# A change to a kernel

A Trainium2 kernel in raw Bass. Each change is traced through the code before it is run; then its result is given, and at the end why.

## The inputs

The reference program's inputs, by name, type and shape:

~~~text
x: float32 [64, 128, 128]
ctx_1024: float32 [64, 77, 128]
L0_attn_W_dq: float32 [128, 32]
L0_attn_W_uq: float32 [32, 128]
L0_attn_W_dkv: float32 [128, 32]
L0_attn_W_uk: float32 [32, 128]
L0_attn_W_uv: float32 [32, 128]
L0_attn_W_o: float32 [128, 128]
L0_xattn_ln_gamma: float32 [128]
L0_xattn_ln_beta: float32 [128]
L0_xattn_w_q: float32 [128, 1024]
L0_xattn_w_kv: float32 [128, 2048]
L0_xattn_w_out: float32 [1024, 128]
L0_xattn_b_out: float32 [128]
L0_xattn_gate: float32 [1]
L0_ffn_Wg: float32 [8, 128]
L0_ffn_W1: float32 [8, 352, 128]
L0_ffn_W2: float32 [8, 352, 128]
L0_ffn_W3: float32 [8, 128, 352]
L1_attn_Wq: float32 [128, 128]
L1_attn_Wk: float32 [128, 128]
L1_attn_Wv: float32 [128, 128]
L1_attn_Wo: float32 [128, 128]
L1_attn_bo: float32 [128]
L1_xattn_Wq: float32 [128, 128]
L1_xattn_bq: float32 [128]
L1_xattn_Wk: float32 [128, 128]
L1_xattn_bk: float32 [128]
L1_xattn_Wv: float32 [128, 128]
L1_xattn_bv: float32 [128]
L1_xattn_Wo: float32 [128, 128]
L1_xattn_bo: float32 [128]
L1_xattn_w1: float32 [64, 3]
L1_xattn_b1: float32 [64]
L1_xattn_w2: float32 [64, 64]
L1_xattn_b2: float32 [64]
L1_xattn_w3: float32 [1, 64]
L1_xattn_b3: float32 [1]
L1_ffn_router_w: float32 [128, 4]
L1_ffn_router_b: float32 [4]
L1_ffn_load_balancer: float32 [4]
L1_ffn_sw_w1: float32 [128, 512]
L1_ffn_sw_w3: float32 [128, 512]
L1_ffn_sw_w2: float32 [512, 128]
L1_ffn_me_eq_w: float32 [128, 128]
L1_ffn_me_eq_b: float32 [128]
L1_ffn_me_wv: float32 [128, 128]
L1_ffn_me_bv: float32 [128]
L1_ffn_me_wo: float32 [128, 128]
L1_ffn_me_bo: float32 [128]
L1_ffn_me_c1w: float32 [128, 256]
L1_ffn_me_c1b: float32 [256]
L1_ffn_me_c2w: float32 [256, 128]
L1_ffn_me_c2b: float32 [128]
L1_ffn_ce_syn_w: float32 [128, 128]
L1_ffn_ce_syn_b: float32 [128]
L1_ffn_ce_wv: float32 [128, 128]
L1_ffn_ce_bv: float32 [128]
L1_ffn_ce_wo: float32 [128, 128]
L1_ffn_ce_bo: float32 [128]
L1_ffn_ce_n1g: float32 [128]
L1_ffn_ce_n1b: float32 [128]
L1_ffn_ce_f1w: float32 [128, 256]
L1_ffn_ce_f1b: float32 [256]
L1_ffn_ce_f2w: float32 [256, 128]
L1_ffn_ce_f2b: float32 [128]
L1_ffn_ce_n2g: float32 [128]
L1_ffn_ce_n2b: float32 [128]
L1_ffn_ce_gen_w: float32 [128, 128]
L1_ffn_ce_gen_b: float32 [128]
L1_ffn_ml_w1: float32 [128, 512]
L1_ffn_ml_b1: float32 [512]
L1_ffn_ml_w2: float32 [512, 128]
L1_ffn_ml_b2: float32 [128]
~~~

## The kernel

This version passes the check below. Parts that the changes do not touch are left out, as marked.

~~~python
from contextlib import ExitStack
import numpy as np
import concourse.bass as bass
import concourse.mybir as mybir
F32 = mybir.dt.float32
F32R = mybir.dt.float32r
BF16 = mybir.dt.bfloat16
I32 = mybir.dt.int32
ALU = mybir.AluOpType
ACT = mybir.ActivationFunctionType
AX = mybir.AxisListType
P = 128
D = 128
HEADS = 16
HD = 8
GROUPS = 4
GROUP = 4
STRIP = 32
EPS = 1e-5
# ... lines 20 to 28 left out
    def step(self, lag):
        if self.fixed and not 0 <= self.t - lag < self.steps:
            return None
        return self.t - lag, (self.odd - lag) % self.ring
def run_slots(eng, slot, steps, lag, unroll=UNROLL):
    ring = max(unroll, UNROLL)
    first = min(-(-(lag + 2) // unroll) * unroll, steps)
    last = steps - (steps - first) % unroll
# ... lines 37 to 44 left out
def wait(eng, sem, value):
    if not (isinstance(value, int) and value <= 0):
        eng.wait_ge(sem, value)
# ... lines 48 to 52 left out
    def sb(name, shape, dt=F32):
        return ctx.enter_context(c.nc.sbuf_tensor(f"{stage}_{name}", shape, dt))
# ... lines 55 to 57 left out
    def sem(name):
        sems.append(c.nc.alloc_semaphore(name=f"{stage}_{name}"))
        return sems[-1]
# ... lines 61 to 66 left out
def norm_scalars(c, second, shift=False):
    nc = c.nc
    ctx, sb, ps, sem = stage_scope(c)
    with ctx:
        dif, var, vpe, root, rec, t1, t2 = (sb(n, [P, c.B]) for n in ("dif", "var", "vpe", "root", "rec", "t1", "t2"))
# ... lines 72 to 74 left out
        me, mo, ve, vo = (c.stats[:, :, k] for k in (1, 4, 2, 5))
        @block.vector
        def _(dve):
# ... lines 78 to 82 left out
            def rsqrt(out, x, k):
                nc.vector.tensor_copy(vpe[:, :], x).then_inc(var_ready, 1)
# ... lines 85 to 111 left out
        def _(act):
            for k in range(2 if second else 1):
                act.wait_ge(var_ready, k + 1)
                nc.scalar.activation(root[:, :], vpe[:, :], ACT.Sqrt).then_inc(root_ready, 1)
def load_inputs(c, keep):
    nc = c.nc
    ctx, sb, ps, sem = stage_scope(c)
# ... lines 119 to 144 left out
def self_attention(c, scale):
    nc, B = c.nc, c.B
    ctx, sb, ps, sem = stage_scope(c)
    with ctx:
# ... lines 149 to 157 left out
        part = sb("part", [P, 2, HEADS], BF16)
# ... lines 159 to 175 left out
        TURN, PROJECT, SCORE, SHIFT, WEIGH, VALUE, LAST, OUT = 1, 2, 3, 4, 5, 6, 7, 8
# ... lines 177 to 182 left out
        def _(pe):
# ... lines 184 to 186 left out
            def scores(at):
                s, u = at
                for g in range(GROUPS):
                    wait(pe, exp_done, (s + SCORE - WEIGH - 1) * GROUPS + g + 1)
# ... lines 191 to 198 left out
            def opened(sl, at):
                s, u = at
                last = GROUPS * upto(sl, s + WEIGH - SCORE + 1)
                for g in range(GROUPS):
                    pe.wait_ge(max_done, last - GROUPS + g + 1)
# ... lines 204 to 217 left out
            def slot(sl):
                projected = sl.step(PROJECT)
# ... lines 220 to 226 left out
                if projected:
# ... lines 228 to 230 left out
                    project(projected, c.a0_q).then_inc(q_ps, 1)
# ... lines 232 to 252 left out
                if at := sl.step(TURN):
# ... lines 254 to 256 left out
                    wait(pe, x_done, s + TURN - LAST)
# ... lines 258 to 260 left out
                if at := sl.step(LAST):
                    s, u = at
                    pe.wait_ge(o_ready, s + 1)
                    wait(pe, xT_ready, upto(sl, s + LAST - TURN + 1))
                    wait(pe, x_done, s)
                    nc.tensor.transpose(ps_oT, o[:, u % 2, :], c.ident[:, :]).then_inc(oT_ps, 1)
                if projected:
                    s, u = projected
                    pe.wait_ge(q_ready, s + 1)
                    project(projected, c.a0_k).then_inc(k_ps, 1)
                    wait(pe, xT_ready, upto(sl, s + PROJECT - TURN + 1))
                    wait(pe, oT_ready, s + PROJECT - LAST + 1)
# ... lines 273 to 285 left out
        def _(act):
# ... lines 287 to 295 left out
            def slot(sl):
                weighed, projected = sl.step(WEIGH), sl.step(PROJECT)
                if projected:
                    s, u = projected
# ... lines 300 to 315 left out
                if at := sl.step(LAST):
# ... lines 317 to 322 left out
                if projected:
                    s, u = projected
# ... lines 325 to 330 left out
                if projected:
                    s, u = projected
# ... lines 333 to 337 left out
                if at := sl.step(0):
                    s, u = at
                    wait(act, xT_ps, s - 1)
                    nc.scalar.activation(xn[:, u % 2, :], c.x[:, s, :], ACT.Identity, scale=c.rstd[:, bass.ds(s, 1)],
                                         bias=c.shift[:, bass.ds(s, 1)]).then_inc(xn_ready, 1)
            run_slots(act, slot, B, LAG)
        @block.sync
        def _(sp):
# ... lines 346 to 351 left out
            wide = c.f0_y.rearrange("(p r) d -> p r d", p=P)
            each = 17
            for n in range(CLEARS):
                sp.wait_ge(x_done, 2 * n + 1)
                sp.dma_start(wide[:, n * each:n * each + each, :],
# ... lines 357 to 363 left out
        def _(dve):
# ... lines 365 to 379 left out
            def slot(sl):
                scored, projected = sl.step(SCORE), sl.step(PROJECT)
# ... lines 382 to 387 left out
                if projected:
                    wait(dve, shift_ready, projected[0] - 3)
                    parts(projected, 0, q, q_signed, q_ready)
# ... lines 391 to 396 left out
                if scored:
# ... lines 398 to 401 left out
                    for n in range(2):
                        nc.vector.tensor_copy(part[:, n, :], left).then_inc(own, 1)
                        dve.wait_ge(own, 4 * s + 2 * n + 1)
                        nc.vector.tensor_copy(pad[:, u % 2, :, :, 3 * HD + n], strips(part[:, n, :]))
                        nc.vector.tensor_tensor(rest[:, n, :], left, part[:, n, :], ALU.subtract).then_inc(own, 1)
# ... lines 407 to 409 left out
                if at := sl.step(OUT):
                    s, u = at
                    dve.wait_ge(x_done, s + 1)
                    nc.vector.bn_stats(c.stats[:, s, :], c.x[:, s, :])
                if projected:
                    wait(dve, sT_ps, projected[0] - 3)
                    parts(projected, 1, k, k_signed, k_ready)
# ... lines 417 to 427 left out
def wide_weights(c):
    nc = c.nc
    ctx, sb, ps, sem = stage_scope(c)
    with ctx:
        bank = [ps(f"bank{n}") for n in range(4)]
# ... lines 433 to 457 left out
        def _(dve):
# ... lines 459 to 462 left out
            nc.vector.tensor_tensor(c.x0_v[1][:, :], c.w["x0_v"][:, :], c.x0_v[0][:, :].bitcast(F32), ALU.subtract).then_inc(done, 1)
            for n in range(4):
                dve.wait_ge(a_hi, n + 1)
                nc.vector.tensor_tensor(heads(c.x0_a[1], n), bank[n][:, :].rearrange("p (h d) -> p h d", h=4),
                                        heads(c.x0_a[0], n).bitcast(F32), ALU.subtract).then_inc(a_lo, 1)
            dve.wait_ge(a_lo, 4)
def cross_attention_wide(c):
    nc, B = c.nc, c.B
    K = c.keys
    DH = 64
    PAIRS = HEADS // 2
    BATCHES = 4
    BODY = 2 * BATCHES
    W = 4 * K
    ctx, sb, ps, sem = stage_scope(c)
    with ctx:
# ... lines 479 to 486 left out
        top = sb("top", [P, HEADS])
        z, rz = sb("z", [P, HEADS]), sb("rz", [P, HEADS])
        p = sb("p", [P, 2, GROUPS, GROUP, K])
# ... lines 490 to 497 stand in the diff
        mask = sb("mask", [P, 2 * BATCHES - 1, EXPERTS], BF16)
        lead, row = sb("lead", [P, BATCHES]), sb("row", [P, 2, BATCHES])
        where = sb("where", [P, 2, 2, BATCHES], mybir.dt.uint32)
# ... lines 501 to 506 left out
        names = ("xn_ready", "xT_ps", "xT_ready", "x_hi_ready", "x_lo_ready", "made_one", "raw_ready", "keys_hi_ready", "keys_lo_ready", "u_ps", "u_hi_ready",
                 "u_ready", "cx_raw_ready", "cx_hi_ready", "cx_lo_ready", "v_ps", "v_ready", "s_ps", "max_done", "d_ready",
                 "exp_done", "z_done", "rz_done", "p_ready", "pT_ps", "pT_ready", "o_ps", "oT_ready", "y_ps", "x_done", "biased")
        (xn_ready, xT_ps, xT_ready, x_hi_ready, x_lo_ready, made_one, raw_ready, keys_hi_ready, keys_lo_ready, u_ps, u_hi_ready,
# ... lines 511 to 519 stand in the diff
        ROUTE, RANK, PLACE, SCATTER = 11, 15, 16, 17
        LAG = SCATTER
        def products(out, left, right, ready):
            nc.tensor.matmul(out, left[0], right[0], start=True, stop=False)
            nc.tensor.matmul(out, left[0], right[1], start=False, stop=False)
            nc.tensor.matmul(out, left[1], right[0], start=False, stop=True).then_inc(ready, 1)
        def made(part, u, n):
            t = uu[part]
            return t[:, :, u % 4, n, :] if u // 4 == 0 else t[:, u % 4, :, n, :]
        def used(part, u, g):
            t = uu[part]
            return t[:, u % 4, g, :, :] if u // 4 == 0 else t[:, g, u % 4, :, :]
        @block.tensor
        def _(pe):
            def scores(at):
                s, u = at
                pe.wait_ge(x_lo_ready, s + 1)
                pe.wait_ge(u_ready, 4 * (s - u % 4 + 4))
                for g in range(GROUPS):
                    wait(pe, pT_ready, 4 * (s + SCORE - WEIGH - 1) + g + 1)
                    products(ps_s[:, g, 0:W], [t[:, u % 2, :] for t in x_part], [used(i, u, g) for i in range(2)], s_ps)
            def projected(at, some):
                s, u = at
                pe.wait_ge(keys_lo_ready, s - u % 4 + 4)
                for n in some:
                    if n < 2 and not (sl_fixed(at) and s <= WEIGH):
                        pe.wait_ge(v_ready, 2 * (s - WEIGH - 1) + n + 1)
                    else:
                        wait(pe, u_ready, 4 * s + n - 1)
                    products(ps_u[n % 2][:, 0:W], [t[:, 4 * (u % 4) + n, :] for t in c.x0_a], [t[:, u // 4, :, :] for t in keys], u_ps)
            def sl_fixed(at):
                return isinstance(at[0], int)
            def outputs(at, half):
                s, u = at
                if half == 0:
                    pe.wait_ge(pT_ready, (s + 1) * 4)
                    pe.wait_ge(v_ready, 2 * (s + 1))
                wait(pe, oT_ready, 2 * s + half)
                for n in range(PAIRS // 2):
                    for odd in range(2):
                        h = half * PAIRS + 2 * n + odd
# ... lines 561 to 563 left out
            def transposes(at, groups):
                s, u = at
                for g in groups:
                    if g == 0:
                        pe.wait_ge(p_ready, s + 1)
                        scored = s + WEIGH - SCORE + 1
                        pe.wait_ge(d_ready, min(scored, B) if sl_fixed(at) else scored)
# ... lines 571 to 574 left out
            def values(at, half):
                s, u = at
                pe.wait_ge(cx_lo_ready, s + 1)
                done = 4 * (s + WEIGH + 1) - 1 + half
                pe.wait_ge(u_ready, min(done, 4 * B) if sl_fixed(at) else done)
                wait(pe, v_ready, 2 * (s - 1) + half + 1)
                products(ps_u[half][0:K, :], [t[:, u % 2, :] for t in cx], [t[:, half * 512:half * 512 + 512] for t in c.x0_v], v_ps)
            def slot(sl):
                spread, valued = sl.step(WEIGH), sl.step(VALUE)
                if at := sl.step(SCORE):
                    scores(at)
                if at := sl.step(0):
                    projected(at, (0, 1))
                if at := sl.step(ROUTE + 1):
# ... lines 589 to 596 left out
                if at := sl.step(LAST):
                    s, u = at
                    wait(pe, r_ready, s + LAST - ROUTE)
                    pe.wait_ge(oT_ready, 2 * (s + 1))
                    turned = s + LAST - TURN
# ... lines 602 to 608 left out
                if at := sl.step(0):
                    projected(at, (2, 3))
# ... lines 611 to 615 left out
                if at := sl.step(TURN):
# ... lines 617 to 619 left out
                    wait(pe, x_done, s + TURN - LAST + 1)
                    nc.tensor.transpose(ps_x, xn[:, u % 2, :], c.ident[:, :]).then_inc(xT_ps, 1)
                if at := sl.step(ROUTE):
                    s, u = at
                    pe.wait_ge(xr_ready, s + 1)
                    wait(pe, rT_ready, s)
                    wait(pe, r_ready, s)
                    wait(pe, x_done, min(s + ROUTE - LAST + 1, B) if sl.fixed else s + ROUTE - LAST + 1)
                    nc.tensor.transpose(ps_rT, xr[:, u, :], c.ident[:, :]).then_inc(rT_ps, 1)
                if (at := sl.step(PLACE)) and at[1] % BATCHES == 0:
                    s, u = at
                    ranked = s + PLACE - ROUTE
# ... lines 632 to 642 left out
        def _(act):
            def projected(at, some):
                s, u = at
                for n in some:
                    act.wait_ge(u_ps, 4 * s + n + 1)
                    nc.scalar.activation(made(0, u, n), ps_u[n % 2][:, 0:W].rearrange("p (b k) -> p b k", b=BATCHES),
                                         ACT.Copy).then_inc(u_hi_ready, 1)
            def outputs(at, half):
                s, u = at
                act.wait_ge(o_ps, 2 * s + half + 1)
                if half == 0:
                    wait(act, y_ps, s - 1)
                nc.scalar.activation(oT[:, u % 2, 4 * half:4 * half + 4, :], ps_o[:, :].rearrange("p (n q) -> p n q", n=4),
# ... lines 656 to 664 left out
            def values(at, half):
                s, u = at
                act.wait_ge(v_ps, 2 * s + half + 1)
                wait(act, o_ps, 2 * (s - 1))
                nc.scalar.activation(v[:, u % 2, half * 512:half * 512 + 512], ps_u[half][0:K, :], ACT.Copy).then_inc(v_ready, 1)
            def slot(sl):
                spread, valued = sl.step(WEIGH), sl.step(VALUE)
                if at := sl.step(0):
                    projected(at, (0, 1))
                if at := sl.step(ROUTE + 1):
# ... lines 675 to 681 left out
                if at := sl.step(SCORE):
                    s, u = at
                    act.wait_ge(d_ready, s + 1)
# ... lines 685 to 687 left out
                if at := sl.step(0):
                    projected(at, (2, 3))
# ... lines 690 to 694 left out
                if at := sl.step(ROUTE):
# ... lines 696 to 704 left out
                if at := sl.step(ROUTE):
# ... lines 706 to 708 left out
                if (at := sl.step(PLACE)) and at[1] % BATCHES == 0:
                    wait(act, pos_read, at[0])
                    nc.scalar.activation(ranks[:, :, :], ps_rank, ACT.Copy).then_inc(pos_ready, BATCHES)
# ... lines 712 to 719 stand in the diff
                    if u % 4 == 0:
                        wait(pool, u_ps, 4 * (s - 4))
                        nc.gpsimd.tensor_copy(raw[:, u // 4, :, :], c.ctx[:, bass.ds(s, BATCHES), :]).then_inc(raw_ready, 4)
# ... lines 723 to 726 left out
                        nc.gpsimd.tensor_tensor(lo, raw[:, u // 4, :, :], hi.bitcast(F32), ALU.subtract).then_inc(keys_lo_ready, 4)
                if at := sl.step(WEIGH):
# ... lines 729 to 731 left out
                    wide = p[:, u % 2, :, :, :].rearrange("p g j k -> p (g j) k")
                    nc.gpsimd.tensor_tensor(wide, wide, rz[:, :].unsqueeze(2).broadcast_to([P, HEADS, K]), ALU.mult).then_inc(p_ready, 1)
# ... lines 734 to 738 left out
                    nc.gpsimd.tensor_tensor(lo, cx_raw[:, u % 2, :], hi.bitcast(F32), ALU.subtract).then_inc(cx_lo_ready, 1)
                if at := sl.step(SPLIT):
                    s, u = at
                    pool.wait_ge(xT_ready, s + 1)
                    wait(pool, s_ps, 4 * (s - 1))
                    hi, lo = (t[:, u % 2, :] for t in x_part)
# ... lines 745 to 750 stand in the diff
                if at := sl.step(TURN):
                    s, u = at
                    pool.wait_ge(xn_ready, s + 1)
                    nc.gpsimd.tensor_tensor(c.x[:, s, :], c.x[:, s, :], c.x0_b[:, :], ALU.add).then_inc(biased, 1)
                if leaving:
                    s, u = leaving
                    for n in range(2):
# ... lines 758 to 763 stand in the diff
        @block.vector
        def _(dve):
            def projected(at, some):
                s, u = at
                for n in some:
                    dve.wait_ge(u_hi_ready, 4 * s + n + 1)
                    nc.vector.tensor_tensor(made(1, u, n), ps_u[n % 2][:, 0:W].rearrange("p (b k) -> p b k", b=BATCHES),
                                            made(0, u, n).bitcast(F32), ALU.subtract).then_inc(u_ready, 1)
            nc.vector.memset(mask[:, 0:BATCHES - 1, :], 0.0)
            nc.vector.tensor_copy(c.f0_count[:, 0:EXPERTS], c.w["x0_region"][:, :]).then_inc(opened, 1)
            dve.wait_ge(opened, 1)
            def chained(sem, each, s):
                n = [0]
                def after(ins):
                    n[0] += BATCHES
# ... lines 779 to 807 stand in the diff
                dve.wait_ge(r_ready, s + BATCHES)
                order = c.w["x0_order"][:, :].unsqueeze(1).broadcast_to(tall)
                def best(score, chosen, value):
                    after(nc.vector.tensor_reduce(value, score, AX.X, ALU.max))
# ... lines 812 to 815 left out
                best(sc[:, u // BATCHES, :, :], top1, c.f0_weight[:, 0, bass.ds(s, BATCHES)])
                after(nc.vector.scalar_tensor_tensor(out=rest[:, :, :], in0=top1[:, :, :], scalar=MASKED, in1=sc[:, u // BATCHES, :, :],
                                                     op0=ALU.mult, op1=ALU.add))
                best(rest[:, :, :], top2, c.f0_weight[:, 1, bass.ds(s, BATCHES)])
                wait(dve, pos_ps, s)
                nc.vector.tensor_tensor(mask[:, BATCHES - 1:, :], top1[:, :, :], top2[:, :, :], ALU.add).then_inc(mask_ready, BATCHES)
            def place(at):
                s, u = at
                after = chained(pos_read, 1, s)
                counted = [c.f0_count[:, bass.ds(2 * s + EXPERTS * n, EXPERTS)] for n in range(2)]
# ... lines 826 to 828 left out
                after = chained(placed_own, 2, s)
                nc.vector.tensor_tensor(eq[:, :, :], top1[:, :, :], pos[:, :, :], ALU.mult)
                after(nc.vector.tensor_tensor(pr[:, :, :], top2[:, :, :], pos[:, :, :], ALU.mult))
                nc.vector.tensor_reduce(row[:, 0, :], eq[:, :, :], AX.X, ALU.add)
                after(nc.vector.tensor_reduce(row[:, 1, :], pr[:, :, :], AX.X, ALU.add))
# ... lines 834 to 844 stand in the diff
                    wait(dve, p_ready, s)
                    nc.vector.tensor_reduce(z[:, :], p[:, u % 2, :, :, :].rearrange("p g j k -> p (g j) k"), AX.X,
                                            ALU.add).then_inc(z_done, 1)
                    dve.wait_ge(z_done, s + 1)
                    nc.vector.reciprocal(rz[:, :], z[:, :]).then_inc(rz_done, 1)
                if at := sl.step(SCORE):
                    s, u = at
                    dve.wait_ge(s_ps, 4 * (s + 1))
                    wait(dve, pT_ps, 4 * (s - 1))
# ... lines 854 to 864 stand in the diff
                    dve.wait_ge(biased, s + 1)
                    nc.vector.tensor_tensor(c.x[:, s, :], c.x[:, s, :], ps_y, ALU.add).then_inc(x_done, 1)
                    dve.wait_ge(x_done, s + 1)
                    nc.vector.bn_stats(c.stats[:, s, :], c.x[:, s, :]).then_inc(stats_done, 1)
                if at := sl.step(0):
                    projected(at, (2, 3))
                if at := sl.step(NORM):
                    s, u = at
# ... lines 873 to 880 stand in the diff
                    place(at)
            run_slots(dve, slot, B, LAG, BODY)
def top_two(c, dve, own, base, score, sel, gt, ge, rank, tri, out):
    nc = c.nc
    T, E = score.shape[1], score.shape[2]
# ... lines 886 to 899 left out
def sparse_experts(c):
    nc, B = c.nc, c.B
    E, H = EXPERTS, 352
    EACH = 4
    LISTS = B // EACH
    ALL = 2 * B + E - 1
    RING = 8
    HALF = 12582912.0
    ctx, sb, ps, sem = stage_scope(c)
    with ctx:
# ... lines 910 to 923 left out
        past, part = sb("past", [P, 2, LISTS * E]), sb("part", [P, 2, 2, LISTS * E])
# ... lines 925 to 946 left out
        UP, TURN, DOWN = 2, 3, 4
        xr, yr = c.f0_x, c.f0_y
# ... lines 949 to 954 left out
        def _(sp):
# ... lines 956 to 961 left out
            for b in range(ALL + DOWN + 1):
                if b < ALL:
# ... lines 964 to 966 left out
                    sp.dma_start(xin[:, b % 4, :], xr[bass.ds(row, P), :]).then_inc(got_in[b % 4], 16)
                o = b - DOWN - 1
                if o >= 0:
# ... lines 970 to 972 left out
                    sp.dma_start(yr[bass.ds(row, P), :], yo[:, o % 4, :]).then_inc(sent[o % 4], 16)
        @block.tensor
        def _(pe):
# ... lines 976 to 984 left out
            for t in range(ALL + DOWN):
                if 0 <= (b := t - UP) < ALL:
                    up = nc.values_load(at_up[0:1, b:b + 1], engines=[pe.engine], min_val=0, max_val=(E - 1) * H,
                                        skip_runtime_bounds_check_because="the expert's number is 0 to 7 before it is scaled")
                    pe.wait_ge(hi_ready, b + 1)
                    pe.wait_ge(lo_ready, b + 1)
                    for w, bank, taken, ready in ((0, ps_g, sg_ready, g_ps), (1, ps_u, act_ready, u_ps)):
                        wait(pe, taken, b - 1)
                        out = bank[b % 2][:, 0:H]
                        nc.tensor.matmul(out, x_hi[:, b % 2, :], w_hi[w][:, bass.ds(up, H)], start=True, stop=False)
                        nc.tensor.matmul(out, x_hi[:, b % 2, :], w_lo[w][:, bass.ds(up, H)], start=False, stop=False)
                        nc.tensor.matmul(out, x_lo[:, b % 2, :], w_hi[w][:, bass.ds(up, H)], start=False, stop=True).then_inc(ready, 1)
                if 0 <= (b := t - DOWN) < ALL:
                    down = nc.values_load(at_down[0:1, b:b + 1], engines=[pe.engine], min_val=0, max_val=(E - 1) * 3 * D,
                                          skip_runtime_bounds_check_because="the expert's number is 0 to 7 before it is scaled")
                    pe.wait_ge(aT_ready, b + 1)
                    wait(pe, y_ready, b)
                    for j in range(3):
                        ins = nc.tensor.matmul(ps_y[:, 0:D], aT[:, b % 2, j * P:j * P + P], w3[:, bass.ds(down + j * D, D)],
# ... lines 1004 to 1034 left out
        def _(pool):
# ... lines 1036 to 1040 left out
            for e in range(E):
                nc.gpsimd.indirect_dma_start(xr[:, :], bass.IndirectOffsetOnAxis(pad_row[:, e:e + 1], 0), zeros[:, :],
                                             None).then_inc(filled, 16)
            for i in range(B):
# ... lines 1045 to 1048 left out
                for n in range(2):
                    nc.gpsimd.indirect_dma_start(yg[:, i % RING, n, :], None, yr[:, :],
                                                 bass.IndirectOffsetOnAxis(c.f0_index[:, n, i:i + 1], 0)).then_inc(gathered[i % RING], 16)
        @block.vector
        def _(dve):
            n_own = [0]
            def after(ins):
                n_own[0] += 1
                ins.then_inc(own, 1)
                dve.wait_ge(own, n_own[0])
            def combine(i):
# ... lines 1060 to 1063 left out
                nc.vector.bn_stats(c.stats[:, i, :], c.x[:, i, :]).then_inc(added, 1)
# ... lines 1065 to 1067 left out
            after(nc.vector.memset(off[:, LISTS * E:], float(REGION * E - 2 * B)))
# ... lines 1069 to 1072 left out
            after(nc.vector.tensor_tensor(n0[:, :, :], counted[:, 1:, :], rows_of.unsqueeze(1).broadcast_to(long), ALU.subtract))
# ... lines 1074 to 1077 left out
            for k in range(3):
                old, new = run[k % 2], run[1 - k % 2]
                after(nc.vector.tensor_tensor(new[:, :, 4:], old[:, :, 4:], old[:, :, 4 - 2 ** k:4 + E - 2 ** k], ALU.add))
            upto = run[1][:, :, 4:]
            later, sooner = blocks[:, 1:, :], blocks[:, 0:LISTS, :]
            after(nc.vector.tensor_tensor(n1[:, :, :], upto[:, 1:, :], upto[:, 0:LISTS, :], ALU.subtract))
            after(nc.vector.tensor_tensor(own_end[:, :, :], n1[:, :, :], upto[:, 0:LISTS, E - 1:E].broadcast_to(long), ALU.add))
            after(nc.vector.tensor_tensor(start_of[:, :, :], own_end[:, :, :], later, ALU.subtract))
            flat_off = off[:, 0:LISTS * E].rearrange("p (l e) -> p l e", e=E)
            after(nc.vector.tensor_tensor(flat_off, blocks_of.unsqueeze(1).broadcast_to(long), start_of[:, :, :], ALU.subtract))
            after(nc.vector.tensor_tensor(step_b[:, :], off[:, 1:], off[:, 0:LISTS * E], ALU.subtract))
# ... lines 1089 to 1091 left out
            for n, steps in enumerate((step_b[:, :], step_e)):
                ins = nc.vector.tensor_tensor(part[:, n, :, :], past[:, :, :], steps.unsqueeze(1).broadcast_to(pair), ALU.mult)
# ... lines 1094 to 1099 left out
            nc.vector.tensor_scalar(at_down[:, :], ps_list[0:1, 2 * P:2 * P + ALL], float(3 * D), None, ALU.mult).then_inc(listed, 1)
            for n in range(2):
                dve.wait_ge(split_hi, n + 1)
                nc.vector.tensor_tensor(w_lo[n][:, :], raw[n][:, :], w_hi[n][:, :].bitcast(F32), ALU.subtract).then_inc(split_lo, 1)
            dve.wait_ge(padded, 1)
            done = 0
            for t in range(ALL + DOWN):
# ... lines 1107 to 1111 left out
                if t < ALL:
                    dve.wait_ge(hi_ready, t + 1)
                    wait(dve, u_ps, t - 1)
                    nc.vector.tensor_tensor(x_lo[:, t % 2, :], ps_x[t % 2][:, 0:P], x_hi[:, t % 2, :].bitcast(F32),
                                            ALU.subtract).then_inc(lo_ready, 1)
# ... lines 1117 to 1125 left out
def attention_over_heads(c):
    nc, B = c.nc, c.B
    A = P // HEADS
    ctx, sb, ps, sem = stage_scope(c)
    with ctx:
# ... lines 1131 to 1133 left out
        top, dif = sb("top", [P, HEADS]), sb("dif", [P, 2, HEADS, HEADS])
# ... lines 1135 to 1146 left out
        TURN, PROJECT, MULTIPLY, SCORE, WEIGH, SPREAD, LAST = 1, 2, 3, 4, 5, 6, 7
# ... lines 1148 to 1189 left out
        def _(act):
            def slot(sl):
# ... lines 1192 to 1196 left out
                if at := sl.step(0):
                    s, u = at
                    wait(act, xT_ps, s - 1)
                    nc.scalar.activation(xn[:, u % 2, :], c.x[:, s, :], ACT.Identity, scale=c.rstd[:, bass.ds(s, 1)],
                                         bias=c.shift[:, bass.ds(s, 1)]).then_inc(xn_ready, 1)
# ... lines 1202 to 1215 left out
                if at := sl.step(SCORE):
# ... lines 1217 to 1219 left out
                    nc.scalar.activation(weights_of(u), dif[:, u % 2, :, :], ACT.Exp, scale=HD ** -0.5).then_inc(exp_done, 1)
# ... lines 1221 to 1236 left out
        def _(dve):
            def slot(sl):
# ... lines 1239 to 1254 left out
                if at := sl.step(SCORE):
# ... lines 1256 to 1261 left out
                    nc.vector.tensor_tensor(dif[:, u % 2, :, :], score, top[:, :].unsqueeze(2).broadcast_to([P, HEADS, HEADS]),
                                            ALU.subtract).then_inc(dif_ready, 1)
# ... lines 1264 to 1271 left out
def cross_attention_tempered(c):
    nc, B = c.nc, c.B
    K = c.keys
    GRP = 8
    RING = 13
# ... lines 1277 to 1281 left out
    ctx, sb, ps, sem = stage_scope(c)
    with ctx:
# ... lines 1284 to 1286 left out
        e, sq = sb("e", [P, 2, HEADS, K]), sb("sq", [P, 2, HEADS, K])
# ... lines 1288 to 1313 left out
        TURN, PROJECT, SCORE, WEIGH, SQUARE = 1, 2, 3, 4, 5
        GATE = GRP + SQUARE
        TEMPER = GATE + 1
        SPREAD, VALUE, LAST = TEMPER + 1, TEMPER + 2, TEMPER + 3
# ... lines 1318 to 1320 left out
        def step(t, lag):
            return t - lag if 0 <= t - lag < B else None
# ... lines 1323 to 1329 left out
        def _(pe):
            nc.tensor.matmul(ps_z[:, 0:D], c.w["x1_bv"][:, :], c.w["x1_o"][:, :], start=True, stop=True).then_inc(b_ps, 1)
            for t in range(SLOTS):
# ... lines 1333 to 1340 left out
                if (s := step(t, SCORE)) is not None:
                    pe.wait_ge(k_bd_ready, s + 1)
                    wait(pe, d_ready, s)
                    wait(pe, pT_ready, GROUPS * (s + SCORE - SPREAD))
# ... lines 1345 to 1348 left out
                if (s := step(t, TURN)) is not None:
                    pe.wait_ge(xn_ready, s + 1)
                    wait(pe, x_done, s + TURN - LAST)
# ... lines 1352 to 1377 left out
                if (s := step(t, LAST)) is not None:
                    pe.wait_ge(o_ready, s + 1)
                    pe.wait_ge(xT_ready, min(s + LAST - TURN + 1, B))
# ... lines 1381 to 1385 left out
                if (s := step(t, SPREAD)) is not None:
                    pe.wait_ge(p_ready, s + 1)
                    pe.wait_ge(d_ready, min(s + SPREAD - SCORE + 1, B))
# ... lines 1389 to 1407 left out
        def _(act):
            act.wait_ge(made, 1)
            for t in range(SLOTS):
                k = gated(t)
                if (s := step(t, WEIGH)) is not None:
                    act.wait_ge(d_ready, s + 1)
# ... lines 1414 to 1474 left out
        def _(pool):
            nc.gpsimd.memset(v1[:, :, :, :], 1.0).then_inc(made, 1)
            pool.wait_ge(bias_ready, 1)
            for t in range(SLOTS):
# ... lines 1479 to 1484 left out
                if (s := step(t, WEIGH)) is not None:
                    pool.wait_ge(e_ready, s + 1)
                    wait(pool, sq_done, s - 1)
                    nc.gpsimd.tensor_tensor(sq[:, s % 2, :, :], e[:, s % 2, :, :], e[:, s % 2, :, :], ALU.mult).then_inc(sq_ready, 1)
                if (s := step(t, TEMPER)) is not None:
# ... lines 1490 to 1492 left out
                    wide = d[:, s % RING, :, :, :].rearrange("p g j k -> p (g j) k")
# ... lines 1494 to 1499 left out
        def _(dve):
            n_own = [0]
            def after(ins):
                n_own[0] += 1
                ins.then_inc(own, 1)
                dve.wait_ge(own, n_own[0])
            dve.wait_ge(b_ps, 1)
            nc.vector.tensor_tensor(t_bias[:, :], ps_z[:, 0:D], c.w["x1_bo"][:, :], ALU.add).then_inc(bias_ready, 1)
            for t in range(SLOTS):
                k = gated(t)
                if (s := step(t, SCORE)) is not None:
# ... lines 1511 to 1518 left out
                    nc.vector.tensor_tensor(d[:, s % RING, :, :, :], scores, top.unsqueeze(3).broadcast_to([P, GROUPS, GROUP, K]),
                                            ALU.subtract).then_inc(d_ready, 1)
# ... lines 1521 to 1524 left out
                if (s := step(t, SQUARE)) is not None:
                    a, b = row(s)
                    dve.wait_ge(sq_ready, s + 1)
                    nc.vector.tensor_reduce(t_sq[:, a, b, :], sq[:, s % 2, :, :], AX.X, ALU.add).then_inc(sq_done, 1)
# ... lines 1529 to 1532 left out
                if k is not None:
# ... lines 1534 to 1536 left out
                    nc.vector.tensor_scalar(lt2[:, :], lt1[:, :], float(np.log(10.0)), None, ALU.min).then_inc(lt_ready, 1)
# ... lines 1538 to 1553 left out
                if n is not None:
                    last = GRP * n + GRP
                    dve.wait_ge(z_done, last)
                    dve.wait_ge(sq_done, last)
                    dve.wait_ge(ksum_done, last)
                    dve.wait_ge(q_ready, last)
# ... lines 1560 to 1572 left out
    ctx, sb, ps, sem = stage_scope(c)
# ... lines 1574 to 1577 left out
        c.f1_me, c.f1_me_b = sb("me", [D, 2, D]), sb("me_b", [P, 2])
# ... lines 1579 to 1595 left out
def chain_weights(c):
    nc, f = c.nc, c.f1
    ctx, sb, ps, sem = stage_scope(c)
    with ctx:
        m1, m2, mo = sb("m1", [D, 2 * D]), sb("m2", [D, 2 * D]), sb("mo", [D, D])
# ... lines 1601 to 1610 left out
        me = c.f1_me[:, :, :].rearrange("p n d -> p (n d)")
        @block.tensor
        def _(pe):
# ... lines 1614 to 1624 left out
            nc.tensor.matmul(po[:, 0:D], f["ce_synT"][:, :], mo[:, :], start=True, stop=True).then_inc(o_ps, 1)
# ... lines 1626 to 1641 left out
        def _(dve):
# ... lines 1643 to 1648 left out
            nc.vector.tensor_tensor(mo[:, :], po[:, 0:D], c.ident[:, :], ALU.add).then_inc(o_done, 1)
# ... lines 1650 to 1656 left out
            for n, (name, w) in enumerate(split):
                dve.wait_ge(hi_done, n + 1)
                hi, lo = c.f1_parts[name]
                nc.vector.tensor_tensor(lo[:, :, :], w[:, :, :], hi[:, :, :].bitcast(F32), ALU.subtract).then_inc(lo_done, 1)
def tiled(c, t):
    return t[:, :, :].rearrange("p (s i) d -> p s i d", i=T6)
def route(c):
    nc = c.nc
    B, T, E = c.B, T6, 4
    steps = B // T
    ctx, sb, ps, sem = stage_scope(c)
    with ctx:
        xn = sb("xn", [P, 2, T, D])
        xT = sb("xT", [D, 2, T, P])
        lg, sc, top, dif, e = (sb(n, [P, B, k]) for n, k in (("lg", E), ("sc", E), ("top", 1), ("dif", E), ("e", E)))
# ... lines 1672 to 1700 left out
        def _(act):
            def slot(sl):
                if at := sl.step(1):
# ... lines 1704 to 1707 left out
                    wide = ps_x[:, :].rearrange("p (i t) -> p i t", i=T)
                    nc.scalar.activation(hi4[:, s, :, :], wide, ACT.Copy).then_inc(hi_ready, 1)
                    nc.scalar.activation(xT[:, u % 2, :, :], wide, ACT.Copy).then_inc(xT_ready, 1)
            run_slots(act, slot, steps, LAG)
            act.wait_ge(dif_ready, 1)
            nc.scalar.activation(e[:, :, :], dif[:, :, :], ACT.Exp).then_inc(exp_done, 1)
        @block.vector
        def _(dve):
            def slot(sl):
# ... lines 1717 to 1727 left out
                if at := sl.step(2):
# ... lines 1729 to 1731 left out
                    nc.vector.tensor_tensor(lo4[:, s, :, :], xT[:, u % 2, :, :], hi4[:, s, :, :].bitcast(F32), ALU.subtract).then_inc(lo_done, 1)
            run_slots(dve, slot, steps, LAG)
            count = [0]
            def after(ins):
                count[0] += 1
                ins.then_inc(own, 1)
                dve.wait_ge(own, count[0])
# ... lines 1739 to 1745 left out
            nc.vector.tensor_tensor(dif[:, :, :], sc[:, :, :], per_token(top), ALU.subtract).then_inc(dif_ready, 1)
# ... lines 1747 to 1754 left out
def hidden_expert(c, expert, func, w1, w_gated, bias1, w2, bias2):
    nc = c.nc
    T, N = T6, T6 * P
    steps = c.B // T
    C = c.f1_parts[w1][0].shape[1]
    ctx, sb, ps, sem = stage_scope(c)
    with ctx:
# ... lines 1762 to 1775 left out
        def _(pe):
# ... lines 1777 to 1781 left out
            def slot(sl):
# ... lines 1783 to 1790 left out
                if at := sl.step(1):
# ... lines 1792 to 1794 left out
                    for i in range(T):
                        part = ps_y[u % 2][:, i * P:i * P + P]
# ... lines 1797 to 1840 left out
def normed_expert(c, expert):
    nc, f = c.nc, c.f1
    T, N = T6, T6 * P
    steps = c.B // T
    ctx, sb, ps, sem = stage_scope(c)
    with ctx:
        xr = sb("xr", [D, 2, T, P])
        full = sb("full", [P, 2, T, D])
        yb = sb("yb", [P, T, D])
        st = sb("st", [P, 2, T, 6])
        both, dif, dif2, sq, mean, var, vpe, root, rstd = (
            sb(n, [P, 2, T]) for n in ("both", "dif", "dif2", "sq", "mean", "var", "vpe", "root", "rstd"))
# ... lines 1853 to 1859 left out
        xr_ready, f_ps, f_ready, y_ps, y_done = (sem(n) for n in ("xr_ready", "f_ps", "f_ready", "y_ps", "y_done"))
# ... lines 1861 to 1869 left out
        def _(pe):
# ... lines 1871 to 1877 left out
            def slot(sl):
# ... lines 1879 to 1882 left out
                if at := sl.step(1):
                    s, u = at
                    pe.wait_ge(xr_ready, s + 1)
                    wait(pe, full_ready[0], s)
                    for i in range(T):
                        part = pre[0][:, i * P:i * P + P]
                        ins = nc.tensor.matmul(part, xr[:, u % 2, i, :], c.f1_ce[:, :], start=True, stop=True)
                    ins.then_inc(pre_ps[0], 1)
                if at := sl.step(3):
# ... lines 1892 to 1894 left out
                    for i in range(T):
                        part = pre[1][:, i * P:i * P + P]
# ... lines 1897 to 1907 left out
                if at := sl.step(4):
# ... lines 1909 to 1911 left out
                    for i in range(T):
                        part = ps_y[:, i * P:i * P + P]
# ... lines 1914 to 1917 left out
        def _(act):
# ... lines 1919 to 1927 left out
            def roots(at, k):
                s, u = at
                act.wait_ge(var_ready[k], s + 1)
                nc.scalar.activation(root[:, k, :], vpe[:, k, :], ACT.Sqrt).then_inc(root_ready[k], 1)
# ... lines 1932 to 1954 left out
        def _(pool):
            def slot(sl):
                if at := sl.step(0):
                    s, u = at
                    wait(pool, pre_ps[0], s - 1)
                    nc.gpsimd.tensor_tensor(xr[:, u % 2, :, :], hi4[:, s, :, :].bitcast(F32), lo4[:, s, :, :].bitcast(F32), ALU.add).then_inc(xr_ready, 1)
            run_slots(pool, slot, steps, LAG)
        @block.vector
        def _(dve):
            def statistics(at, k):
# ... lines 1965 to 1973 left out
                me, mo, ve, vo = (st[:, k, :, n] for n in (1, 4, 2, 5))
# ... lines 1975 to 1977 left out
                nc.vector.tensor_tensor(sq[:, k, :], ve, vo, ALU.add).then_inc(ag_done[k], 1)
                dve.wait_ge(ag_done[k], 3 * s + 1)
                nc.vector.tensor_scalar(mean[:, k, :], both[:, k, :], 0.5, None, ALU.mult)
                nc.vector.tensor_tensor(dif2[:, k, :], dif[:, k, :], dif[:, k, :], ALU.mult).then_inc(ag_done[k], 1)
# ... lines 1982 to 1985 left out
                nc.vector.tensor_scalar(vpe[:, k, :], var[:, k, :], 1.0 / D, EPS, ALU.mult, ALU.add).then_inc(var_ready[k], 1)
            def normalised(at, k):
                s, u = at
                dve.wait_ge(root_ready[k], s + 1)
                nc.vector.reciprocal(rstd[:, k, :], root[:, k, :]).then_inc(rstd_done[k], 1)
# ... lines 1991 to 2021 left out
    ctx, sb, ps, sem = stage_scope(c)
# ... lines 2023 to 2046 left out
def decoder(nc, inp, out, batches):
    c = Core(nc, inp, out, batches)
    B = batches
    c.f0_x, c.f0_y = (nc.dram_tensor(f"f0_rows_{n}", (P * (REGION * EXPERTS + SPARE), D), F32, kind="Internal").ap()
# ... lines 2051 to 2053 left out
        def sb(name, shape, dt=F32, life=whole):
            return life.enter_context(nc.sbuf_tensor(name, shape, dt))
        c.x = sb("x", [P, B, D])
        c.stats = sb("stats", [P, B, 6])
        c.mean, c.rstd, c.shift = sb("mean", [P, B]), sb("rstd", [P, B]), sb("shift", [P, B])
# ... lines 2059 to 2141 left out
def layouts(inputs):
# ... lines 2143 to 2166 left out
    E, H = a["L0_ffn_W1"].shape[:2]
# ... lines 2168 to 2223 left out
def kernel(**inputs):
# ... lines 2225 to 2228 left out
    B = arrays["x"].shape[0]
# ... lines 2230 to 2234 left out
~~~

## The check

Each version is built for the chip and then run in the instruction-level simulator with its race detector on. The run must end, and the outputs must be finite and agree with the reference within bounds. A version can fail by a data race, a semaphore race, a deadlock, NaN or inf, wrong values, a read of memory that it has not written, or a refusal by the build. The simulator fills memory that was never written with NaN and refuses most reads of bytes that still belong to an earlier tile.

## Change 1, to the kernel above

~~~diff
--- before.py
+++ after.py
@@ -490,8 +490,7 @@
         pT = sb("pT", [K, 2, HEADS, P])
         oT = sb("oT", [P, 2, PAIRS, P])
         xr, rT = sb("xr", [P, BODY, D]), sb("rT", [P, 2, P])
-        st, half = sb("st", [P, 7, BATCHES]), sb("half", [P, BATCHES], I32)
-        root = [sb(f"root{n}", [P, BATCHES], I32) for n in range(3)]
+        st, half, minus = sb("st", [P, 10, BATCHES]), sb("half", [P, BATCHES]), sb("minus", [P, BATCHES])
         tall = [P, BATCHES, EXPERTS]
         sc, ranks = sb("sc", [P, 2, BATCHES, EXPERTS]), sb("ranks", [P, BATCHES + 1, EXPERTS])
         eq, pr, rest, pos, top1, top2 = (sb(n, tall) for n in ("eq", "pr", "rest", "pos", "first_of", "second_of"))
@@ -511,9 +510,9 @@
          u_ready, cx_raw_ready, cx_hi_ready, cx_lo_ready, v_ps, v_ready, s_ps, max_done, d_ready,
          exp_done, z_done, rz_done, p_ready, pT_ps, pT_ready, o_ps, oT_ready, y_ps, x_done, biased) = (sem(n) for n in names)
         names = ("scaled", "xr_ready", "rT_ps", "rT_ready", "r_ps", "r_ready", "own", "mask_ready", "pos_ps", "pos_ready", "pos_read", "placed",
-                 "opened", "placed_own", "stats_done")
+                 "opened", "placed_own", "stats_done", "rated")
         (scaled, xr_ready, rT_ps, rT_ready, r_ps, r_ready, own, mask_ready, pos_ps, pos_ready, pos_read, placed,
-         opened, placed_own, stats_done) = (sem(n) for n in names)
+         opened, placed_own, stats_done, rated) = (sem(n) for n in names)
         scattered = [sem(f"scattered{n}") for n in range(BODY)]
         block = ctx.enter_context(nc.Block())
         NORM, TURN, SPLIT, SCORE, WEIGH, VALUE, LAST = 1, 2, 3, 4, 5, 6, 7
@@ -712,8 +711,34 @@
             run_slots(act, slot, B, LAG, BODY)
         @block.gpsimd
         def _(pool):
+            nc.gpsimd.memset(half[:, :], 0.5).then_inc(made_one, 1)
+            nc.gpsimd.memset(minus[:, :], -0.5).then_inc(made_one, 1)
             nc.gpsimd.memset(one[:, :], 1.0).then_inc(made_one, 1)
-            pool.wait_ge(made_one, 1)
+            pool.wait_ge(made_one, 3)
+            def scalars(at):
+                last, u = at
+                s = last - BATCHES + 1
+                n = [0]
+                def after(ins):
+                    n[0] += BATCHES
+                    ins.then_inc(scaled, BATCHES)
+                    pool.wait_ge(scaled, 9 * s + n[0])
+                both, dif, sq, dif2, wide, var, vpe, rough, square, part = (st[:, n, :] for n in range(10))
+                me, mo, ve, vo = (c.stats[:, bass.ds(s, BATCHES), k] for k in (1, 4, 2, 5))
+                mean, rstd = (t[:, bass.ds(s, BATCHES)] for t in (c.mean, c.rstd))
+                nc.gpsimd.tensor_tensor(both, me, mo, ALU.add)
+                nc.gpsimd.tensor_tensor(dif, me, mo, ALU.subtract)
+                after(nc.gpsimd.tensor_tensor(sq, ve, vo, ALU.add))
+                nc.gpsimd.tensor_tensor(mean, both, half[:, :], ALU.mult)
+                after(nc.gpsimd.tensor_tensor(dif2, dif, dif, ALU.mult))
+                after(nc.gpsimd.tensor_scalar(wide, dif2, D / 4, None, ALU.mult))
+                after(nc.gpsimd.tensor_tensor(var, wide, sq, ALU.add))
+                after(nc.gpsimd.tensor_scalar(vpe, var, 1.0 / D, EPS, ALU.mult, ALU.add))
+                after(nc.gpsimd.tensor_tensor(rough, vpe, minus[:, :], ALU.pow))
+                after(nc.gpsimd.tensor_tensor(square, rough, rough, ALU.mult))
+                after(nc.gpsimd.tensor_tensor(part, square, vpe, ALU.mult))
+                after(nc.gpsimd.tensor_scalar(var, part, -0.5, 1.5, ALU.mult, ALU.add))
+                nc.gpsimd.tensor_tensor(rstd, var, rough, ALU.mult).then_inc(rated, BATCHES)
             def slot(sl):
                 if at := sl.step(0):
                     s, u = at
@@ -745,6 +770,9 @@
                     nc.gpsimd.tensor_tensor(hi, xT[:, u % 2, :], one[:, :].broadcast_to([P, P]), ALU.mult).then_inc(x_hi_ready, 1)
                     pool.wait_ge(x_hi_ready, s + 1)
                     nc.gpsimd.tensor_tensor(lo, xT[:, u % 2, :], hi.bitcast(F32), ALU.subtract).then_inc(x_lo_ready, 1)
+                rated_now = sl.step(LAST)
+                if rated_now and rated_now[1] % BATCHES == BATCHES - 1:
+                    pool.wait_ge(stats_done, rated_now[0] + 1)
                 leaving = sl.step(SCATTER)
                 if leaving and leaving[1] % BATCHES == 0:
                     pool.wait_ge(placed, leaving[0] + BATCHES)
@@ -758,6 +786,8 @@
                         at = where[:, u // BATCHES, n, u % BATCHES:u % BATCHES + 1]
                         nc.gpsimd.indirect_dma_start(c.f0_x[:, :], bass.IndirectOffsetOnAxis(at, 0), xr[:, u, :],
                                                      None).then_inc(scattered[u], 16)
+                if rated_now and rated_now[1] % BATCHES == BATCHES - 1:
+                    scalars(rated_now)
             run_slots(pool, slot, B, LAG, BODY)
             for u in range(BODY):
                 pool.wait_ge(scattered[u], 2 * 16 * B // BODY)
@@ -779,29 +809,6 @@
                     ins.then_inc(sem, BATCHES)
                     dve.wait_ge(sem, each * s + n[0])
                 return after
-            def scalars(at):
-                last, u = at
-                s = last - BATCHES + 1
-                after = chained(scaled, 15, s)
-                dve.wait_ge(stats_done, last + 1)
-                me, mo, ve, vo = (c.stats[:, bass.ds(s, BATCHES), k] for k in (1, 4, 2, 5))
-                mean, rstd = (t[:, bass.ds(s, BATCHES)] for t in (c.mean, c.rstd))
-                both, dif, sq, dif2, var, vpe, t = (st[:, n, :] for n in range(7))
-                nc.vector.tensor_tensor(both, me, mo, ALU.add)
-                nc.vector.tensor_tensor(dif, me, mo, ALU.subtract)
-                after(nc.vector.tensor_tensor(sq, ve, vo, ALU.add))
-                nc.vector.tensor_scalar(mean, both, 0.5, None, ALU.mult)
-                after(nc.vector.tensor_tensor(dif2, dif, dif, ALU.mult))
-                after(nc.vector.scalar_tensor_tensor(out=var, in0=dif2, scalar=D / 4, in1=sq, op0=ALU.mult, op1=ALU.add))
-                after(nc.vector.tensor_scalar(vpe, var, 1.0 / D, EPS, ALU.mult, ALU.add))
-                after(nc.vector.tensor_scalar(half[:, :], vpe.bitcast(I32), 1, None, ALU.arith_shift_right))
-                after(nc.vector.tensor_scalar(root[0][:, :], half[:, :], -1.0, float(0x5f3759df), ALU.mult, ALU.add))
-                for n in range(3):
-                    old = root[n][:, :].bitcast(F32)
-                    after(nc.vector.scalar_tensor_tensor(out=t, in0=old, scalar=-0.5, in1=old, op0=ALU.mult, op1=ALU.mult))
-                    after(nc.vector.tensor_tensor(var, t, vpe, ALU.mult))
-                    new = rstd if n == 2 else root[n + 1][:, :].bitcast(F32)
-                    after(nc.vector.scalar_tensor_tensor(out=new, in0=var, scalar=1.5, in1=old, op0=ALU.add, op1=ALU.mult))
             def rank(at):
                 s, u = at
                 after = chained(own, 11, s)
@@ -834,11 +841,6 @@
                 nc.vector.tensor_copy(c.f0_index[:, :, bass.ds(s, BATCHES)], row[:, :, :])
                 nc.vector.tensor_copy(where[:, u // BATCHES, :, :], row[:, :, :]).then_inc(placed, BATCHES)
             def slot(sl):
-                if at := sl.step(ROUTE):
-                    s, u = at
-                    wait(dve, scattered[u], 4 * (s - u))
-                    nc.vector.tensor_scalar(xr[:, u, :], c.x[:, s, :], c.mean[:, bass.ds(s, 1)], c.rstd[:, bass.ds(s, 1)],
-                                            ALU.subtract, ALU.mult).then_inc(xr_ready, 1)
                 if at := sl.step(WEIGH):
                     s, u = at
                     dve.wait_ge(exp_done, s + 1)
@@ -854,11 +856,20 @@
                     data = ps_s[:, :, 0:W].rearrange("p g (j k) -> p g j k", j=GROUP)
                     each = top[:, :].rearrange("p (g j) -> p g j", g=GROUPS)
                     nc.vector.tensor_reduce(each, data, AX.X, ALU.max).then_inc(max_done, 1)
+                if at := sl.step(0):
+                    projected(at, (0, 1))
+                if at := sl.step(SCORE):
+                    s, u = at
                     dve.wait_ge(max_done, s + 1)
                     nc.vector.tensor_tensor(p[:, u % 2, :, :, :], data, each.unsqueeze(3).broadcast_to([P, GROUPS, GROUP, K]),
                                             ALU.subtract).then_inc(d_ready, 1)
-                if at := sl.step(0):
-                    projected(at, (0, 1))
+                if at := sl.step(ROUTE):
+                    s, u = at
+                    wait(dve, scattered[u], 4 * (s - u))
+                    if u % BATCHES == 0:
+                        dve.wait_ge(rated, s + BATCHES)
+                    nc.vector.tensor_scalar(xr[:, u, :], c.x[:, s, :], c.mean[:, bass.ds(s, 1)], c.rstd[:, bass.ds(s, 1)],
+                                            ALU.subtract, ALU.mult).then_inc(xr_ready, 1)
                 if at := sl.step(LAST):
                     s, u = at
                     dve.wait_ge(y_ps, s + 1)
@@ -873,8 +884,6 @@
                     wait(dve, xT_ps, s - 1)
                     nc.vector.tensor_scalar(xn[:, u % 2, :], c.x[:, s, :], c.mean[:, bass.ds(s, 1)], c.rstd[:, bass.ds(s, 1)],
                                             ALU.subtract, ALU.mult).then_inc(xn_ready, 1)
-                if (at := sl.step(LAST)) and at[1] % BATCHES == BATCHES - 1:
-                    scalars(at)
                 if (at := sl.step(RANK)) and at[1] % BATCHES == 0:
                     rank(at)
                 if (at := sl.step(PLACE)) and at[1] % BATCHES == 0:
~~~

### Trace

1. The diff, hunk by hunk.
 - Tiles: `st` goes from 7 to 10 rows of BATCHES; `half` goes from I32 to F32; `minus` is new; the three `root` tiles go.
 - Semaphores: `rated` is added.
 - Pool prologue: memsets of `half`, `minus` and `one`; `made_one` is awaited at 3. A Pool `scalars` is defined, using `scaled` and `rated`.
 - Pool slot: `stats_done` is awaited before `leaving`; `scalars(rated_now)` runs at the end.
 - DVE: `scalars` is removed with its `stats_done` wait. ROUTE's `xr` write moves below `projected(at, (0, 1))` and gains a wait on `rated`. The SCORE subtract moves behind that `projected`. The LAST call to `scalars` goes.

2. Space. With BATCHES = 4 a row is 16 bytes per partition. `st` grows by 48, `minus` adds 16, `root` frees 48. Net growth is 16 bytes before padding, so no sum is needed.

3. Names. Does `for n in range(10)` destroy `n = [0]`? It is inside a generator expression, which has its own scope, so `after` keeps the list. Ten names take ten rows. `half` as a parameter of `outputs` and `values` is local and does not meet the tile. `chained` remains for `rank` and `place`. `data` and `each` are set in the first SCORE block of `slot` and used in the second under the same condition, and `projected` is a separate function. All resolve.

4. `scaled` arithmetic. The calls to `after` are sq, dif2, wide, var, vpe, rough, square, part and the second var: nine. Each adds 4, so a group adds 36. Group s=0 waits 4, 8, ..., 36. Group s=4 starts at `9 * s` = 36 and waits 40 to 72. The last group s=B-4 ends at 9B. The count agrees. Only Pool increments `scaled`, and each increment is awaited before the next, so no wait can be met by a different one.

5. Data flow inside Pool. `mean` reads `both`, which was issued before `sq`; the wait is on `sq`. Is `both` finished? The Trainium skill's GPSIMD page says a core starts N+1 as it finishes its share of N, and completion requires all eight cores. So sq's completion covers both and dif. Every operand keeps its partition, so no core reads another core's partitions. `var` is overwritten after vpe read it and was awaited. The final rstd reads `var` and `rough`, both awaited. In the next group, the rows it reads are rewritten only after several newer Pool instructions have completed. Nothing is read unwritten: every row of `st` is written first, and `half` and `minus` are filled before `made_one` reaches 3.

6. `made_one`. Three increments, one printed wait at 3, so it needs all three. Further users in omitted lines cannot be judged; the printed users of `one` are Pool's own.

7. Legality. All operands are SBUF fp32, so the skill's ban on PSUM for GPSIMD is not touched. `c.stats[:, bass.ds(s, BATCHES), k]` is a strided view with a run-time offset, and Pool already takes run-time slices. Is `ALU.pow` accepted for a Pool tensor_tensor? The Trainium skill does not say, and no printed line uses it. This is an open dependence, not a shown refusal.

8. Values. Variance: sq + 32·dif² over 128 plus EPS, positive. rough = vpe^-0.5. The correction is (1.5 - 0.5·rough²·vpe)·rough, the same Newton step as the removed one. If rough is close, rstd is close to fp32 precision. No sign or factor is wrong; `mean` is 0.5·both as before.

9. Crossing from DVE to Pool. Group 0: LAST of slots 0 to 3 runs at t=7 to 10. At t=10, u=3, Pool waits `stats_done` >= 4. DVE's four bn_stats each add 1, giving 4 exactly after slot 3. The removed `dve.wait_ge(stats_done, last + 1)` is thus carried by Pool's own wait, and the reads of c.stats are covered. Middle group s=8: wait at t=18 for 12. Last group: wait for B.

10. Writing `c.mean` and `c.rstd` from Pool: can DVE's NORM still be reading those columns? NORM of slot 3 runs at t=4 on DVE, ahead of its bn_stats at t=10, whose completion Pool awaits. In-order Vector execution closes it. Later NORM reads are other columns.

11. Crossing back. At t=11, ROUTE s=0, u=0, DVE waits `rated` >= 4; Pool adds 4 with rstd. The mean write is older on the same queue and lies before several awaited operations. Slots 1 to 3 have u%4 != 0 and stand behind the same DVE wait. Slot 4 at t=15 waits 8, after Pool's t=14 group. Last group waits B. The final values of `rated`, `scaled` and `stats_done` are all awaited.

12. Deadlock through `stats_done`: Pool's wait at t=10 stands before TURN's `biased`, `leaving` and the scatter. Does DVE LAST at t=10 need anything behind it? It waits `biased` >= 4 for slot 3; slot 3's bias was at t=5. ROUTE at t=10 does not run yet; at t=18 it handles s=7, whose xr[7] needs scattered[7] >= 0. At t=19, s=8, u=0: scattered[0] >= 32; slot 0's two scatters are issued at t=17. Pool's `stats_done` wait at t=18 is only for DVE's LAST in t=18. PE's inputs from Pool in that slot (`x_lo_ready`, `cx_lo_ready`, `p_ready`) are issued above the wait. No cycle in printed lines.

13. Deadlock through the moved SCORE subtract: `d_ready` now waits behind `u_hi_ready` of projected 0 and 1. ACT runs `projected(at, (0, 1))` before its SCORE `d_ready` wait. PE runs scores, then projected(0,1), and only later transposes, which hold the `d_ready` wait. Its `v_ready` wait is 2·(t-6)+n+1. `values` waits `u_ready` at 4·(s+6)-1+half, which fits s=t-5 in slot t, so v of t-6 belongs to slot t-1. PE therefore reaches projected without the new subtract.

14. PSUM. Could ps_s be rewritten before the delayed subtract? PE transposes for s=t-5 wait `d_ready` >= t-3, which covers slot t-4's subtract; next slot's scores follow on PE. The later read remains covered. `p` and `top` keep their waits `pT_ps` and `max_done`.

15. Weighing. The riskiest ordered access is DVE's ROUTE read of mean and rstd written on Pool; `dve.wait_ge(rated, s + BATCHES)` closes it, and `stats_done` closes the opposite direction. The remaining uncertainty is Pool's acceptance and precision of `pow`. The forecast is a pass, with refusal by the build as the leading alternative.

Verdict before the run: it passes the check (chance of passing: 75 in 100).

### Result

The version failed with a data race.

~~~text
PsumBankConflict: PSUM bank conflict (core 0): PE WRITE(x0_ps_s) and the earlier DVE READ(x0_ps_s) both use PSUM bank 0, partitions 0-31, and nothing orders them: the earlier instruction is DVE instruction #1290 and engine PE is only synchronized with DVE instructions through #1289.
Prior Instruction I-10181 : DVE TensorTensor wait:S[x0_max_done]>=1 out=[dt.float32@x0_p_set:[[2464, 128], [1, 1232]]] in=[dt.float32@x0_ps_s_set:[[2048, 128], [512, 4], [1, 308]], dt.float32@x0_top_set:[[16, 128], [1, 16], [0, 77]]] op=AluOpType.subtract  update:S[x0_d_ready]++1
Current Instruction I-3668 :  PE Matmult wait:S[x0_u_ready]>=16 out=[dt.float32@x0_ps_s_set:[[2048, 128], [1, 308]]] in=[dt.float32r@x0_uu_hi_set+1232:[[4928, 128], [1, 308]], dt.float32r@x0_x_hi_set+128:[[256, 128], [1, 128]]] start_tensor_calc=True stop_tensor_calc=False tile_size=(128, 128) tile_position=(0, 0) 
~~~

## Trying a fix

The DVE line, waiting `max_done` >= 1, is SCORE's subtract for s=0 in t=4, reading `ps_s`. The PE line is `scores(1)` in t=5: `x_hi` offset 128 is u=1, and 4 * (1 - 1 + 4) gives `u_ready` >= 16, reached in t=3. Its `pT_ready` values are not positive, so those waits drop out. Transposes first wait `d_ready` in t=5, after `scores(1)`. In t=4 PE's `projected(at, (2, 3))` waits `u_ready` 17 and 18. These used to follow the subtract on DVE; moving it below `projected(at, (0, 1))` lost that. Step 14 counts only slots with transposes. `scores` must itself await the previous subtract, `d_ready` >= s. That keeps the moved subtract; every slot's scores get the same rule, and from s=2 the transposes already supply it.

~~~diff
--- before.py
+++ after.py
@@ -535,4 +535,5 @@
                 pe.wait_ge(x_lo_ready, s + 1)
                 pe.wait_ge(u_ready, 4 * (s - u % 4 + 4))
+                wait(pe, d_ready, s)
                 for g in range(GROUPS):
                     wait(pe, pT_ready, 4 * (s + SCORE - WEIGH - 1) + g + 1)
~~~

For s=1 the wait is `d_ready` >= 1, so the reported read ends before the write; s=0 adds no wait. Later values equal what the preceding slot's transposes awaited. The awaited subtract needs only PE's scores and `projected(at, (0, 1))` of the preceding slot, both issued earlier, so no cycle forms. No tile or semaphore is added. Pool's `pow`, first due in t=10, and left-out users of `made_one` remain the main risks, but a pass is likelier. Chance of passing: 82 in 100.

The patched version passed the check.

The run confirms that the added wait, not run on a chip, cures the fault. It takes back no line of the change. Every `scores` from s=1 carries the wait, but it adds an order only at s=1. That the transposes supply it from s=2 rests partly on left-out lines, where `transposes` is called. The forecast's "needs only PE's scores and `projected(at, (0, 1))`" is false: that subtract also stands behind DVE's waits on `pT_ps` and, once WEIGH runs, `exp_done`. The same wait placed at the end of slot 4 on PE would serve too.

## Why change 1 failed

The rule is that a read of a PSUM bank must be ordered before another engine's next write to the same bank and quadrant, for example by a wait on the read's own increment or on that of a compute or drain instruction that follows it on its queue, made by the writer or passed to it through other engines' waits. Before the change the increments of DVE's `projected(at, (0, 1))` were such later ones. A chip could meet this fault: the Trainium skill's PSUM page says a TensorE write and a VectorE read on one bank and quadrant at once raise `PSUM_COLLISION` and mostly give the reader wrong data.

The trace in hindsight. Step 14 is where it went wrong. It asked the right question and closed it with "PE transposes for s=t-5 wait `d_ready` >= t-3, which covers slot t-4's subtract". The arithmetic holds from t=5. At t=4, however, WEIGH would be s=-1, and `step` returns None for it in a fixed slot. The step took a steady-state wait as present on every trip.

Running slots 4 and 5 by hand would have shown it. Step 13 noticed that PE reaches `projected` without the new subtract, but used this only against deadlock.

The doubt about `ALU.pow` in step 7 was no fault here: it stands unchanged in the patched version, and the check accepts it.

To carry over. When an instruction moves behind another whose semaphore increment a different engine awaits, recount what that wait still covers in every slot, and separately in the first pipeline slots, where waits with values of 0 or less are skipped and later stages have not started.
